# A change to a kernel

A Trainium2 kernel in raw Bass. Each change is traced through the code before it is run; then its result is given, and at the end why.

## The inputs

The reference program's inputs, by name, type and shape:

~~~text
x: float32 [16, 100, 512]
ctx_1024: float32 [16, 361, 256]
pos_1xS: int32 [1, 100]
mask_BxS_ik0: int32 [16, 100]
L0_xattn_ln_in_w: float32 [512]
L0_xattn_ln_post_attn_w: float32 [512]
L0_xattn_ln_post_cross_w: float32 [512]
L0_xattn_v_qkv: float32 [512, 1536]
L0_xattn_l_qkv: float32 [512, 1536]
L0_xattn_v_dense: float32 [512, 512]
L0_xattn_l_dense: float32 [512, 512]
L0_xattn_cq_w: float32 [512, 256]
L0_xattn_ckv_w: float32 [256, 512]
L0_xattn_cdense_w: float32 [256, 512]
L0_xattn_v_gate: float32 [512, 1376]
L0_xattn_v_up: float32 [512, 1376]
L0_xattn_v_down: float32 [1376, 512]
L0_xattn_l_gate: float32 [512, 1376]
L0_xattn_l_up: float32 [512, 1376]
L0_xattn_l_down: float32 [1376, 512]
L1_xattn_W_mem: float32 [512, 256]
L1_xattn_W_gate: float32 [512, 1024]
L1_xattn_b_gate: float32 [512]
L1_xattn_norm_w: float32 [512]
~~~

## The kernel

This version passes the check below. Parts that the changes do not touch are left out, as marked.

~~~python
from contextlib import ExitStack
import numpy as np
import concourse.bass as bass
from concourse import mybir
F32 = mybir.dt.float32
F32R = mybir.dt.float32r
BF16 = mybir.dt.bfloat16
I32 = mybir.dt.int32
ALU = mybir.AluOpType
ACT = mybir.ActivationFunctionType
AX_X = mybir.AxisListType.X
B, S, H = 16, 100, 512
N = B * S
# ... lines 14 to 48 left out
def build(nc, d, out):
# ... lines 50 to 52 left out
    def sem(name):
        n_sem[0] += 1
        stage_sems.append(nc.alloc_semaphore(name=f"{name}_{n_sem[0]}"))
        return stage_sems[-1]
# ... lines 57 to 63 left out
    with ctx:
# ... lines 65 to 73 left out
        with ExitStack() as st:
            big = sbuf(st, "big", [P, 2, IT * 2 * G], F32R)
            q_parts = big[:, 0, 0:4 * N].rearrange("p (k t b s) -> p k t b s", k=2, t=2, b=B)
            cctx = q_parts[:, :, 0, :, :].bitcast(F32)
            with ExitStack() as s1:
                q_rows = sbuf(s1, "q_rows", [P, KT, B, S])
                with ExitStack() as s2:
                    kv = sbuf(s2, "kv", [P, 2 * KT, B, S])
                    qkv_chain(nc, sem, sbuf, d, big, q_rows, kv, hT, is_v, con, wcol, flag, ps, ones)
                    end_stage()
                    self_attention(nc, sem, sbuf, d, q_rows, kv, ps, con, ident)
                    end_stage()
                dense_chain(nc, sem, sbuf, d, big, q_rows, q_parts, hT, is_v, con, wcol, flag, ps, ones)
                end_stage()
            cross_attention(nc, sem, sbuf, d, big, q_parts, cctx, ps, con, ident)
            end_stage()
            g_parts = mlp_chain(nc, sem, sbuf, d, hT, is_v, con, wcol, flag, big, ps, ones)
            end_stage()
            am = sbuf(st, "am", [P, 2, B, S])
            memory_attention(nc, sem, sbuf, d, g_parts, am, bank, con, ident)
            end_stage()
            tail_chain(nc, sem, sbuf, d, big, am, hT, con, wcol, ps, ones, out)
def wait_apart(eng, passed, sem, value):
    eng.wait_ge(sem, value)
    eng.sem_inc(passed, 1)
def qkv_chain(nc, sem, sbuf, d, big, q_rows, kv, hT, is_v, con, wcol, flag, ps, ones):
# ... lines 100 to 103 left out
    with ExitStack() as st:
# ... lines 105 to 121 left out
        for m, (h, n) in enumerate(tiles):
# ... lines 123 to 127 left out
        place = {u: (n % 8, n // 8 + 1) for n, u in enumerate(uses)}
# ... lines 129 to 137 left out
        (w_col_loaded, con_loaded, tok_loaded, pos_loaded, step, hot_ready, masks_ready, copied, w_apart, w_high, w_low, w_used, masked, high, low, squared,
         summed, inverse, angles, swapped, sined, cosed) = (
            sem(n) for n in ("w_col_loaded", "con_loaded", "tok_loaded", "pos_loaded", "step", "hot_ready", "masks_ready", "copied", "w_apart", "w_high",
                             "w_low", "w_used", "masked", "high", "low", "squared", "summed", "inverse", "angles", "swapped", "sined",
                             "cosed"))
        x_loaded = [sem("x_loaded") for _ in range(NG)]
        w_loaded = [sem("w_loaded") for _ in range(4)]
        ready, taken = [sem("ready") for _ in range(8)], [sem("taken") for _ in range(8)]
# ... lines 146 to 166 left out
        with nc.Block() as block:
# ... lines 168 to 195 left out
            def _(pe):
# ... lines 197 to 201 left out
                def product(acc, j, e, s, kt, start, stop):
                    for i, (w, part) in enumerate(((whi, 0), (wlo, 0), (whi, 1))):
# ... lines 204 to 239 left out
                for m, (h, n) in enumerate(tiles):
# ... lines 241 to 257 left out
            def _(act):
# ... lines 259 to 299 left out
                for m, (h, n) in enumerate(tiles):
# ... lines 301 to 312 left out
            def _(pool):
# ... lines 314 to 348 left out
                for m, (h, n) in enumerate(tiles):
# ... lines 350 to 366 left out
            def _(dve):
# ... lines 368 to 388 left out
                def rotate(h, n):
                    m = rotated(h, n)
                    for s in range(2):
                        b, k = place["qkv", h, n, s]
                        dve.wait_ge(ready[b], k)
                        if m:
                            b0, k0 = place["qkv", *turning_tiles[m - 1], s]
                            dve.wait_ge(taken[b0], k0)
# ... lines 397 to 431 left out
                for m, (h, n) in enumerate(tiles):
# ... lines 433 to 446 left out
def self_attention(nc, sem, sbuf, d, q_rows, kv, ps, con, ident):
    T = NH // 4
    STEPS = 2 * B
    with ExitStack() as st:
# ... lines 451 to 460 left out
        (c_loaded, c_ready, v_turned, v_ready, scored, maxed, exped, inverted, normed, turned, copied, weighted, stored) = (
            sem(x) for x in ("c_loaded", "c_ready", "v_turned", "v_ready", "scored", "maxed", "exped", "inverted", "normed", "turned",
# ... lines 463 to 536 left out
                    act.activation(v[b % 2][:, :], vb[0:S, 0:H], ACT.Copy).then_inc(v_ready, 1)
                for s in range(STEPS):
                    exponents(s)
                    if s % 2:
                        keep_v(s // 2)
            @block.gpsimd
            def _(pool):
                for s in range(STEPS):
                    pool.wait_ge(inverted, s + 1)
                    pool.tensor_tensor(probs[s % 3][:, :, :], probs[s % 3][:, :, :], rden[s % 2][:, :].unsqueeze(2).to_broadcast([S, 2 * T, S]),
                                       ALU.mult).then_inc(normed, 1)
            @block.vector
            def _(dve):
                def row_max(s):
                    dve.wait_ge(scored, s + 1)
                    if s >= 2:
                        dve.wait_ge(exped, s - 1)
                    dve.tensor_reduce(neg_max[s % 2][:, :].rearrange("p (i t) -> p i t", i=2), scores(s).rearrange("p i (t k) -> p i t k", t=T),
                                      AX_X, ALU.max, negate=True).then_inc(maxed, 1)
                def invert(s):
                    dve.wait_ge(exped, s + 1)
                    if s >= 2:
                        dve.wait_ge(normed, s - 1)
                    dve.reciprocal(rden[s % 2][:, :], den[s % 2][:, :]).then_inc(inverted, 1)
                def copy_turned(s):
                    b = s // 2
                    dve.wait_ge(turned, s + 1)
                    if b >= 2:
                        dve.wait_ge(weighted, b - 1)
                    dve.tensor_copy(probs_t[b % 2][:, s % 2], ps[0:S, 4:6, 0:T * S]).then_inc(copied, 1)
                def store(b):
                    dve.wait_ge(weighted, b + 1)
                    dve.tensor_copy(q_rows[:, :, b, :], xb[:, 0:T * S].rearrange("p (t s) -> p t s", t=T)).then_inc(stored, 1)
                dve.wait_ge(c_loaded, 16)
                dve.tensor_copy(causal[:, :], causal_f.rearrange("p j k -> p (j k)")).then_inc(c_ready, 1)
                dve.tensor_copy(ident_b[:, :], ident[0:S, 0:S]).then_inc(c_ready, 1)
                for s in range(STEPS + 4):
                    if 0 <= s - 2 < STEPS:
                        invert(s - 2)
                    if 0 <= s - 3 < STEPS:
                        copy_turned(s - 3)
                    if s < STEPS:
                        row_max(s)
                    if s >= 5 and s % 2:
                        store((s - 5) // 2)
def cross_attention(nc, sem, sbuf, d, big, q_parts, cctx, ps, con, ident):
    MP = M + 1
    NP = NH // 2
    NQ = NH // 4
    KROWS = 3 * CHD
    STACK = 2 * KROWS
    FULL = STACK + 2
    AHEAD = 3
    FIRST = -14
    with ExitStack() as st:
        def many(n, name, shape, dt=F32):
            return [sbuf(st, f"{name}{i}", shape, dt) for i in range(n)]
        qd = nc.dram_tensor("cross_q", (B, 2, 3, P, S), F32R, kind="Internal").ap()
        kd = nc.dram_tensor("cross_k", (2, 2, 3, P, MP), F32R, kind="Internal").ap()
        od = nc.dram_tensor("cross_o", (P, 2, B, S), F32, kind="Internal").ap()
        w_kv = sbuf(st, "w_kv", [P, 2, 2 * CC])
        k_raw = w_kv[:, :, 0:MP]
        w_hi = sbuf(st, "w_hi", [P, 2, 2 * CC], F32R)
        w_lo = sbuf(st, "w_lo", [P, 2, 2 * CC], F32R)
        ctx_raw = many(2, "ctx_raw", [P, 2, MP])
        ctx_hi, ctx_lo = many(3, "ctx_hi", [P, 2, MP], F32R), many(3, "ctx_lo", [P, 2, MP], F32R)
        k_hi, k_lo = many(2, "k_hi", [P, 2, MP], F32R), many(2, "k_lo", [P, 2, MP], F32R)
        ks = [big[:, 1, i * NP * MP:(i + 1) * NP * MP].rearrange("p (h m) -> p h m", h=NP) for i in range(3)]
        qs = [big[:, 0, 4 * N:4 * N + 2 * NP * S].rearrange("p (t h s) -> p t h s", t=2, h=NP), *many(2, "qs", [P, 2, NP, S], F32R)]
        vs = many(3, "vs", [MK, MT, NH, 2 * CHD])
        neg_max = many(2, "neg_max", [S, 4])
        m_parts = many(2, "m_parts", [S, 4, 32], F32R)
        probs_t = many(2, "probs_t", [MK, MT, 4 * S])
        den, got = sbuf(st, "den", [P, NQ * S]), sbuf(st, "got", [P, NQ * S])
        nrm = [t[:, :] for t in many(2, "nrm", [P, NQ * S])]
        sc, st_ps, ob, mb, xb = ps[:, 0:2, :], ps[:, 2:5, :], ps[:, 5, :], ps[:, 6, :], ps[:, 7, :]
        (w_loaded, w_high, w_ready, ctx_high, ctx_low, x_ready, k_high, k_split, x_taken, scored, maxed, m_high, m_split, max_turned,
         max_placed, shifted, exped, weighted, out_taken, den_moved, inverted, normed, q_filled, k_filled, m_cleared, ones_set, back) = (
            sem(x) for x in ("w_loaded", "w_high", "w_ready", "ctx_high", "ctx_low", "x_ready", "k_high", "k_split", "x_taken", "scored",
                             "maxed", "m_high", "m_split", "max_turned", "max_placed", "shifted", "exped", "weighted", "out_taken",
# ... lines 617 to 623 stand in the diff
                b = (n + lag) // 4
                if n % 4 == phase and 0 <= b < B:
                    out.append((b, r))
            return sorted(out, key=lambda c: c[1])
        order = [c for n in range(FIRST, 4 * B) for c in chunks(n)]
        place = {c: i for i, c in enumerate(order)}
        def natural(w, kt):
            return w[:, kt, 0:CC].rearrange("c (e p d) -> c e d p", e=2, d=CHD)
        def turned(w, kt):
            return w[:, kt, 0:CC].rearrange("c (e d p) -> c e d p", e=2, d=CHD)
        def quad(n):
            return n // NQ, n % NQ
        with nc.Block() as block:
            @block.sync
            def _(sp):
                def load_context(b):
                    if b >= 2:
                        sp.wait_ge(ctx_low, b - 1)
                    sp.dma_start(ctx_raw[b % 2][:, :, :], d["ctx_t"][b]).then_inc(ctx_loaded[b % 2], 16)
# ... lines 643 to 650 stand in the diff
                        sp.wait_ge(k_stacked[(b - 2) % 3], 16 * ((b - 2) // 3 + 1))
# ... lines 652 to 658 stand in the diff
                        sp.dma_start(qs[b % 3][e * KROWS:e * KROWS + KROWS, e, :, :].bitcast(F32),
                                     qd[b, e].rearrange("k (d p) s -> (k d) p s", d=CHD).bitcast(F32)).then_inc(q_stacked[b % 3], 16)
                def stack_keys(b):
                    sp.wait_ge(k_written[b % 2], 48 * (b // 2 + 1))
                    if b >= 3:
                        sp.wait_ge(shifted, NQ * (b - 2))
                    sp.dma_start(ks[b % 3][0:STACK, :, :].bitcast(F32),
                                 kd[b % 2].rearrange("e k (d p) c -> (e k d) p c", d=CHD).bitcast(F32)).then_inc(k_stacked[b % 3], 16)
                def write_rows(b):
                    sp.wait_ge(normed, b + 1)
                    for j in range(4):
                        pp, e = j // 2, j % 2
                        to = od[:, e, b, :].rearrange("(q pp d) s -> pp d q s", pp=2, d=CHD)[pp]
                        sp.dma_start(to, nrm[b % 2][2 * CHD * j:2 * CHD * j + CHD].rearrange("d (q s) -> d q s", q=NQ)).then_inc(o_written[b % 2], 16)
                def fetch_rows(c):
                    for r in range(2):
                        sp.wait_ge(o_written[r], 64 * (2 * c + 2))
                    sp.dma_start(cctx[:, :, 4 * c:4 * c + 4, :], od[:, :, 4 * c:4 * c + 4, :]).then_inc(back, 16)
                sp.dma_start(w_kv[:, :, :], d["w_ckv"]).then_inc(w_loaded, 16)
# ... lines 678 to 698 stand in the diff
                            fetch_rows(b // 4 - 1)
                sp.wait_ge(back, 16 * (B // 4))
            @block.gpsimd
            def _(pool):
                for tile in qs:
                    pool.memset(tile[:, :, :, :].bitcast(F32), 0.0).then_inc(q_filled, 1)
                def split_context(b):
                    pool.wait_ge(ctx_high, b + 1)
                    pool.tensor_tensor(ctx_lo[b % 3][:, :, :], ctx_raw[b % 2][:, :, :], ctx_hi[b % 3][:, :, :].bitcast(F32),
                                       ALU.subtract).then_inc(ctx_low, 1)
                def take_keys(b, r):
                    pool.wait_ge(x_taken, place[b, r] + 1)
                    if b >= 2:
                        pool.wait_ge(k_written[b % 2], 48 * (b // 2))
                    pool.tensor_copy(k_hi[b % 2][:, r, :], k_raw[:, r, :]).then_inc(k_high, 1)
                    pool.wait_ge(k_high, 2 * b + r + 1)
                    pool.tensor_tensor(k_lo[b % 2][:, r, :], k_raw[:, r, :], k_hi[b % 2][:, r, :].bitcast(F32), ALU.subtract).then_inc(k_split, 1)
                def split_max(m):
                    if m == 0:
                        pool.wait_ge(m_cleared, 2)
                    pool.wait_ge(maxed, 2 * m + 2)
                    if m >= 2:
                        pool.wait_ge(max_turned, m - 1)
                    tile = m_parts[m % 2]
                    pool.tensor_copy(tile[:, :, 0], neg_max[m % 2][:, :]).then_inc(m_high, 1)
                    pool.wait_ge(m_high, m + 1)
                    pool.tensor_tensor(tile[:, :, 1], neg_max[m % 2][:, :], tile[:, :, 0].bitcast(F32), ALU.subtract).then_inc(m_split, 1)
                split_context(0)
                for n in range(FIRST, NQ * B):
                    if 0 <= n + AHEAD - 1 < NQ * B:
                        split_max(n + AHEAD - 1)
                    for b, r in chunks(n):
                        if r < 2:
                            take_keys(b, r)
                    if n % NQ == 0 and 1 <= n // NQ + 4 < B:
                        split_context(n // NQ + 4)
            @block.tensor
            def _(pe):
                def make(c):
# ... lines 738 to 743 stand in the diff
                    for kt in range(2):
                        for n, (w, x) in enumerate(((w_hi, hi), (w_lo, hi), (w_hi, lo))):
                            start, stop = kt == 0 and n == 0, kt == 1 and n == 2
                            if r < 2:
                                ins = pe.matmul(xb[:, 0:MP], w[:, kt, r * P:r * P + P], x[:, kt, :], start=start, stop=stop)
                            else:
                                m0 = (r - 2) * (MK - 1)
                                ins = pe.matmul(xb[0:MK, 0:CC], x[:, kt, m0:m0 + MK], w[:, kt, CC:2 * CC], start=start, stop=stop)
                    ins.then_inc(x_ready, 1)
                def score(m, pp):
                    b, q = quad(m)
                    if q == 0 and pp == 0:
                        pe.wait_ge(k_stacked[b % 3], 16 * (b // 3 + 1))
                        pe.wait_ge(q_stacked[b % 3], 32 * (b // 3 + 1))
                    pair = 2 * m + pp
                    if pair:
                        pe.wait_ge(maxed, pair)
                    p = 2 * q + pp
                    for e in range(2):
                        ins = pe.matmul(sc[0:S, e, 0:MP], qs[b % 3][0:STACK, e, p, :], ks[b % 3][0:STACK, p, :], start=True, stop=True)
                    ins.then_inc(scored, 1)
                def turn_max(m):
                    pe.wait_ge(m_split, m + 1)
                    if m:
                        pe.wait_ge(max_placed, m)
                    for j in range(4):
                        ins = pe.matmul(mb[STACK:P, j * S:j * S + S], m_parts[m % 2][:, j, :].bitcast(F32), ident[0:S, 0:S], start=True, stop=True)
                    ins.then_inc(max_turned, 1)
                def shift(n):
                    b, q = quad(n)
                    if n == 0:
                        pe.wait_ge(k_filled, 3)
                    pe.wait_ge(max_placed, n + 1)
                    if n:
                        pe.wait_ge(exped, n)
                    for pp in range(2):
                        p = 2 * q + pp
                        for kt in range(MT):
                            m0 = kt * (MK - 1)
                            ins = pe.matmul(st_ps[0:MK, kt, pp * 2 * S:pp * 2 * S + 2 * S], ks[b % 3][0:FULL, p, m0:m0 + MK],
                                            qs[b % 3][0:FULL, :, p, :], start=True, stop=True)
                    ins.then_inc(shifted, 1)
                def weigh(n):
                    b, q = quad(n)
                    if q == 0:
                        pe.wait_ge(x_taken, place[b, 4] + 1)
                        if b:
                            pe.wait_ge(out_taken, b)
                    if n == 0:
                        pe.wait_ge(ones_set, 3)
                    pe.wait_ge(exped, n + 1)
                    for kt in range(MT):
                        for j in range(4):
                            h = 2 * q + j // 2 + NP * (j % 2)
                            r0 = 2 * CHD * j
# ... lines 799 to 805 stand in the diff
                        score(m, 0)
                    if 0 <= n < NQ * B:
                        shift(n)
                    for c in todo[:1]:
                        make(c)
                    if 0 <= m < NQ * B:
                        score(m, 1)
                    if 0 <= m - 1 < NQ * B:
                        turn_max(m - 1)
                    if 0 <= n - 1 < NQ * B:
                        weigh(n - 1)
                    for c in todo[1:]:
                        make(c)
            @block.scalar
            def _(act):
                def split_context(b):
                    act.wait_ge(ctx_loaded[b % 2], 16 * (b // 2 + 1))
                    if b >= 3:
                        act.wait_ge(x_ready, place[b - 3, 4] + 1)
                    act.activation(ctx_hi[b % 3][:, :, :], ctx_raw[b % 2][:, :, :], ACT.Copy).then_inc(ctx_high, 1)
                def take_keys(b, r):
                    act.wait_ge(x_ready, place[b, r] + 1)
                    if b >= 1:
                        act.wait_ge(k_split, 2 * b + r - 1)
                    act.activation(k_raw[:, r, :], xb[:, 0:MP], ACT.Copy).then_inc(x_taken, 1)
                def exp(n):
                    act.wait_ge(shifted, n + 1)
                    if n >= 2:
                        act.wait_ge(weighted, n - 1)
                    act.activation(probs_t[n % 2][:, :, :], st_ps[0:MK, :, 0:4 * S], ACT.Exp).then_inc(exped, 1)
                def place_max(m):
                    b, q = quad(m)
                    act.wait_ge(max_turned, m + 1)
                    act.activation(qs[b % 3][STACK:FULL, :, 2 * q:2 * q + 2, :].rearrange("r e p s -> r p e s"),
                                   mb[STACK:FULL, 0:4 * S].rearrange("r (p e s) -> r p e s", p=2, e=2), ACT.Copy).then_inc(max_placed, 1)
                def take_out(b):
                    act.wait_ge(weighted, NQ * (b + 1))
                    if b:
                        act.wait_ge(normed, b)
                    act.activation(got[:, :], ob[:, 0:NQ * S], ACT.Copy).then_inc(out_taken, 1)
                def take_values(b, r):
                    act.wait_ge(x_ready, place[b, r] + 1)
                    if b >= 3:
                        act.wait_ge(weighted, NQ * (b - 2))
                    act.activation(vs[b % 3][:, r - 2, :, 0:CHD], xb[0:MK, 0:CC].rearrange("p (h e) -> p h e", h=NH), ACT.Copy,
                                   scale=con[0:MK, C_ROW + r - 2:C_ROW + r - 1]).then_inc(x_taken, 1)
                act.wait_ge(w_loaded, 16)
                for kt in range(2):
                    act.activation(turned(w_hi, kt), natural(w_kv, kt), ACT.Copy).then_inc(w_high, 1)
                act.activation(w_hi[:, :, CC:2 * CC], w_kv[:, :, CC:2 * CC], ACT.Copy).then_inc(w_high, 1)
                split_context(0)
                for n in range(FIRST, NQ * B + 2):
                    if n % NQ == 1 and 0 <= n // NQ - 1 < B:
                        take_out(n // NQ - 1)
                    if 0 <= n + 1 < NQ * B:
                        place_max(n + 1)
                    if 0 <= n < NQ * B:
                        exp(n)
                    for b, r in chunks(n):
                        if r < 2:
                            take_keys(b, r)
                        else:
                            take_values(b, r)
                    if n % NQ == 0 and 1 <= n // NQ + 4 < B:
                        split_context(n // NQ + 4)
            @block.vector
            def _(dve):
                def row_max(m, pp):
                    dve.wait_ge(scored, 2 * m + pp + 1)
                    if m >= 2 and pp == 0:
                        dve.wait_ge(m_split, m - 1)
                    dve.tensor_reduce(neg_max[m % 2][:, 2 * pp:2 * pp + 2], sc[0:S, :, 0:M], AX_X, ALU.max, negate=True).then_inc(maxed, 1)
                def move_den(b):
                    dve.wait_ge(out_taken, b + 1)
                    dve.stream_shuffle(den[:, :], got[:, :], [CHD + i % CHD for i in range(32)]).then_inc(den_moved, 1)
                def invert(b):
                    dve.wait_ge(den_moved, b + 1)
                    dve.reciprocal(den[:, :], den[:, :]).then_inc(inverted, 1)
                def normalise(b):
                    dve.wait_ge(inverted, b + 1)
                    if b >= 2:
                        dve.wait_ge(o_written[b % 2], 64 * (b // 2))
                    dve.tensor_tensor(nrm[b % 2], got[:, :], den[:, :], ALU.mult).then_inc(normed, 1)
                dve.wait_ge(w_high, 3)
                for kt in range(2):
                    dve.tensor_tensor(turned(w_lo, kt), natural(w_kv, kt), turned(w_hi, kt).bitcast(F32), ALU.subtract).then_inc(w_ready, 1)
                dve.tensor_tensor(w_lo[:, :, CC:2 * CC], w_kv[:, :, CC:2 * CC], w_hi[:, :, CC:2 * CC].bitcast(F32), ALU.subtract).then_inc(w_ready, 1)
                for tile in m_parts:
                    dve.memset(tile[:, :, :].bitcast(F32), 0.0).then_inc(m_cleared, 1)
                for tile in ks:
                    dve.memset(tile[STACK:P, :, :].bitcast(F32), 1.0).then_inc(k_filled, 1)
                for tile in vs:
                    dve.tensor_copy(tile[:, :, :, CHD:2 * CHD],
                                    con[0:MK, C_ROW:C_ROW + MT].unsqueeze(2).unsqueeze(3).to_broadcast([MK, MT, NH, CHD])).then_inc(ones_set, 1)
                for n in range(FIRST, NQ * B + 3):
                    m, b = n + AHEAD, n // NQ
                    if n % NQ == 2 and 0 <= b - 1 < B:
                        normalise(b - 1)
                    if 0 <= m < NQ * B:
                        row_max(m, 0)
                    if n % NQ == 1 and 0 <= b - 1 < B:
                        move_den(b - 1)
                    if 0 <= m < NQ * B:
                        row_max(m, 1)
                    if n % NQ == 1 and 0 <= b - 1 < B:
                        invert(b - 1)
def mlp_chain(nc, sem, sbuf, d, hT, is_v, con, wcol, flag, big, ps, ones):
# ... lines 913 to 915 left out
    with ExitStack() as st:
# ... lines 917 to 919 left out
        language = sem("language")
# ... lines 921 to 936 left out
        index = {r[:4]: j for j, r in enumerate(ring)}
# ... lines 938 to 952 left out
        place = {u: (n % 8, n // 8 + 1) for n, u in enumerate(uses)}
# ... lines 954 to 969 left out
        number = {q: n for n, q in enumerate(pieces)}
        made_by = {q: sum(r[0] == "gu" for r in pieces[:n]) for n, q in enumerate(pieces)}
# ... lines 972 to 980 left out
        w_high, w_low_v, w_low_p, w_used, made, high, low_v, low_p, squared, s_added, inverse, silu_done, scaled, act_high, act_low, \
            parted, added, stored_high = (
                sem(n) for n in ("w_high", "w_low_v", "w_low_p", "w_used", "made", "high", "low_v", "low_p", "squared", "s_added",
                                 "inverse", "silu_done", "scaled", "act_high", "act_low", "parted", "added", "stored_high"))
        w_loaded = [sem("w_loaded") for _ in range(2)]
        ready, taken = [sem("ready") for _ in range(8)], [sem("taken") for _ in range(8)]
# ... lines 987 to 1018 left out
        with nc.Block() as block:
            @block.sync
            def _(sp):
                for j, r in enumerate(ring):
# ... lines 1023 to 1028 left out
            def _(pe):
# ... lines 1030 to 1037 left out
                def products(acc, j, c0, hi, lo, cols, kts, start, stop, await_pieces=None):
                    ins = None
                    for kt in kts:
# ... lines 1041 to 1043 left out
                        for n, (w, v) in enumerate(((whi, hi), (wlo, hi), (whi, lo))):
# ... lines 1045 to 1075 left out
                def down(h, i):
                    for part, kts in enumerate((range(CUT), range(CUT, IT))):
# ... lines 1078 to 1243 left out
            def _(dve):
# ... lines 1245 to 1318 left out
                def finish(k, h, i, part):
# ... lines 1320 to 1332 left out
                    for n, q in enumerate(todo):
# ... lines 1334 to 1352 left out
def dense_chain(nc, sem, sbuf, d, big, ctx, q_parts, hT, is_v, con, wcol, flag, ps, ones):
    RB = KT * P
    SCALE = 1.0 / float(np.sqrt(CHD))
    SLOTS = 8
    bank = [ps[:, i, 0:G] for i in range(8)]
    with ExitStack() as st:
# ... lines 1359 to 1367 left out
        order = {turn: n for n, turn in enumerate(turns)}
# ... lines 1369 to 1373 left out
        place = {u: (n % 8, n // 8 + 1) for n, u in enumerate(uses)}
        language, vision, queries = (0, 2, 4, 6), (1, 3, 5, 7), (8, 9)
        loads = [language[0], language[1], language[2], language[3], queries[0], queries[1], *vision]
        slot = {j: (n, 1) for n, j in enumerate(loads[:SLOTS])}
        slot.update({vision[2]: (slot[queries[0]][0], 2), vision[3]: (slot[queries[1]][0], 2)})
        split = {j: n + 1 for n, j in enumerate(loads)}
        w_high, w_low, w_apart, high_u, low_u, masked, high_c, low_c, squared, summed, inverse, q_high, q_low = (
            sem(n) for n in ("w_high", "w_low", "w_apart", "high_u", "low_u", "masked", "high_c", "low_c", "squared", "summed", "inverse",
                             "q_high", "q_low"))
        w_loaded = [sem("w_loaded") for _ in range(SLOTS)]
        ready, taken = [sem("ready") for _ in range(8)], [sem("taken") for _ in range(8)]
# ... lines 1385 to 1397 left out
        def query(g, n, part):
            return q_parts[:, n, part, :, g * GP:g * GP + GP]
# ... lines 1400 to 1404 left out
        with nc.Block() as block:
            @block.sync
            def _(sp):
                for j in loads:
                    s, m = slot[j]
# ... lines 1410 to 1413 left out
                for s in range(SLOTS):
                    sp.wait_ge(w_loaded[s], 16 * sum(slot[j][0] == s for j in loads))
            @block.tensor
            def _(pe):
# ... lines 1418 to 1423 left out
                def product(acc, j, kt, hi, lo, start, stop):
                    for i, (w, v) in enumerate(((whi, hi), (wlo, hi), (whi, lo))):
# ... lines 1426 to 1465 left out
            def _(act):
                def split_high(j):
                    s, m = slot[j]
# ... lines 1469 to 1542 left out
            def _(dve):
                def split_low(j):
                    s = slot[j][0]
# ... lines 1546 to 1551 left out
                def set_apart(n):
                    (s, m), l = slot[vision[n]], slot[language[n]][0]
# ... lines 1554 to 1619 left out
def memory_attention(nc, sem, sbuf, d, g_parts, am, bank, con, ident):
    MP = M + 1
    with ExitStack() as st:
# ... lines 1623 to 1630 left out
        loaded, mem_loaded = [sem("loaded"), sem("loaded")], [sem("mem_loaded"), sem("mem_loaded")]
        high, low, g_ready, scored, maxed, exped, turned, copied, weighted, inverted, normed, rows_turned, stored, passed = (
            sem(x) for x in ("high", "low", "g_ready", "scored", "maxed", "exped", "turned", "copied", "weighted", "inverted", "normed",
                             "rows_turned", "stored", "passed"))
        with nc.Block() as block:
# ... lines 1636 to 1671 left out
            def _(pe):
                def score(c, r):
# ... lines 1674 to 1677 left out
                    for kt in range(2):
                        for n, (part, m) in enumerate(((0, hi), (1, hi), (0, lo))):
# ... lines 1680 to 1767 left out
def tail_chain(nc, sem, sbuf, d, big, am, hT, con, wcol, ps, ones, out):
    RB = 2 * KT * P
    bank = [ps[:, i, 0:G] for i in range(8)]
    with ExitStack() as st:
# ... lines 1772 to 1779 left out
        (w_high, w_low, a_high, a_low, h_high, h_low, m_high, copied, opened, gated, fused, squared, s_added, inverse, scaled) = (
            sem(n) for n in ("w_high", "w_low", "a_high", "a_low", "h_high", "h_low", "m_high", "copied", "opened", "gated", "fused",
                             "squared", "s_added", "inverse", "scaled"))
        w_loaded = [sem("w_loaded") for _ in range(2)]
        stored = sem("stored")
        ready, taken = [sem("ready") for _ in range(8)], [sem("taken") for _ in range(8)]
# ... lines 1786 to 1793 left out
        place = {u: (n % 8, n // 8 + 1) for n, u in enumerate(uses)}
# ... lines 1795 to 1803 left out
        with nc.Block() as block:
# ... lines 1805 to 1818 left out
            def _(pe):
# ... lines 1820 to 1824 left out
                def context(g):
                    for n in range(KT):
                        acc = open_bank(("context", g, n))
                        for kt in range(2):
# ... lines 1829 to 1831 left out
                            for i, (w, part) in enumerate(((whi, 0), (wlo, 0), (whi, 1))):
# ... lines 1833 to 1838 left out
                def gates(g):
                    for n in range(KT):
# ... lines 1841 to 1843 left out
                        for kt in range(2 * KT):
# ... lines 1845 to 1851 left out
                            for i, (w, part) in enumerate(((whi, 0), (wlo, 0), (whi, 1))):
# ... lines 1853 to 2045 left out
~~~

## The check

Each version is built for the chip and then run in the instruction-level simulator with its race detector on. The run must end, and the outputs must be finite and agree with the reference within bounds. A version can fail by a data race, a semaphore race, a deadlock, NaN or inf, wrong values, a read of memory that it has not written, or a refusal by the build. The simulator fills memory that was never written with NaN and refuses most reads of bytes that still belong to an earlier tile.

## Change 1, to the kernel above

~~~diff
--- before.py
+++ after.py
@@ -617,7 +617,9 @@
                              "den_moved", "inverted", "normed", "q_filled", "k_filled", "m_cleared", "ones_set", "back"))
         ctx_loaded, k_written, o_written = ([sem(f"{x}{i}") for i in range(2)] for x in ("ctx_loaded", "k_written", "o_written"))
         k_stacked, q_stacked = ([sem(f"{x}{i}") for i in range(3)] for x in ("k_stacked", "q_stacked"))
-        q_written = [sem(f"q_written{i}") for i in range(B // 4)]
+        q_written = [sem(f"q_written{i}") for i in range(B // 4 + 1)]
+        runs = [(0, 1), (1, 4), (4, 8), (8, 12), (12, 16)]
+        run_of = {b: r for r, (b0, b1) in enumerate(runs) for b in range(b0, b1)}
         def chunks(n):
             out = []
             for r, (lag, phase) in enumerate(((14, 2), (12, 0), (7, 1), (5, 3), (5, 3))):
@@ -643,8 +645,9 @@
                 def write_queries(c):
                     for e in range(2):
                         for slot, part in enumerate((0, 0, 1)):
-                            sp.dma_start(qd[4 * c:4 * c + 4, e, slot].rearrange("b r s -> r b s").bitcast(F32),
-                                         q_parts[:, e, part, 4 * c:4 * c + 4, :].bitcast(F32)).then_inc(q_written[c], 16)
+                            b0, b1 = runs[c]
+                            sp.dma_start(qd[b0:b1, e, slot].rearrange("b r s -> r b s").bitcast(F32),
+                                         q_parts[:, e, part, b0:b1, :].bitcast(F32)).then_inc(q_written[c], 16)
                 def write_keys(b):
                     sp.wait_ge(k_split, 2 * b + 2)
                     if b >= 2:
@@ -652,7 +655,7 @@
                     for slot, tile in enumerate((k_hi, k_lo, k_hi)):
                         sp.dma_start(kd[b % 2, :, slot].rearrange("e r c -> r e c").bitcast(F32), tile[b % 2][:, :, :].bitcast(F32)).then_inc(k_written[b % 2], 16)
                 def stack_queries(b):
-                    sp.wait_ge(q_written[b // 4], 96)
+                    sp.wait_ge(q_written[run_of[b]], 96)
                     if b >= 3:
                         sp.wait_ge(shifted, NQ * (b - 2))
                     for e in range(2):
@@ -678,21 +681,24 @@
                 load_context(0)
                 load_context(1)
                 write_queries(0)
-                for b in range(3):
-                    sp.wait_ge(q_filled, b + 1)
-                    stack_queries(b)
+                sp.wait_ge(q_filled, 1)
+                stack_queries(0)
+                write_queries(1)
                 for n in range(FIRST, NQ * B + 2):
                     b, phase = n // NQ, n % NQ
+                    if phase == 2 and 0 <= b + 3 < B:
+                        write_keys(b + 3)
                     if phase == 2 and 2 <= b + 6 < B:
                         load_context(b + 6)
-                    if phase == 2 and 0 <= b + 3 < B:
-                        write_keys(b + 3)
                     if phase == 0 and 0 <= b + 2 < B:
                         stack_keys(b + 2)
+                    if phase == 0 and b in (-2, -1):
+                        sp.wait_ge(q_filled, b + 4)
+                        stack_queries(b + 3)
                     if phase == 0 and 3 <= b + 2 < B:
                         stack_queries(b + 2)
-                    if phase == 3 and b in (-3, -1, 3):
-                        write_queries({-3: 1, -1: 2, 3: 3}[b])
+                    if phase == 3 and b in (-1, 3, 7):
+                        write_queries({-1: 2, 3: 3, 7: 4}[b])
                     if phase == 1 and 0 <= b - 1 < B:
                         write_rows(b - 1)
                         if b % 4 == 0:
@@ -738,6 +744,8 @@
                     b, r = c
                     if r == 0:
                         pe.wait_ge(ctx_low, b + 1)
+                    if c == (0, 2):
+                        pe.wait_ge(w_ready, 3)
                     if place[c]:
                         pe.wait_ge(x_taken, place[c])
                     hi, lo = ctx_hi[b % 3], ctx_lo[b % 3]
@@ -799,7 +807,7 @@
                             ins = pe.matmul(ob[r0:r0 + 2 * CHD, q * S:q * S + S], vs[b % 3][:, kt, h, :],
                                             probs_t[n % 2][:, kt, j * S:j * S + S], start=kt == 0, stop=kt == MT - 1)
                     ins.then_inc(weighted, 1)
-                pe.wait_ge(w_ready, 3)
+                pe.wait_ge(w_ready, 2)
                 for n in range(FIRST, NQ * B + 1):
                     m, todo = n + AHEAD, chunks(n)
                     if 0 <= m < NQ * B:
~~~

### Trace

1. The hunks, in order.
 a. `q_written` grows from 4 to 5 semaphores; `runs` and `run_of` are new.
 b. `write_queries(c)` copies batches `b0:b1` of `q_parts` into `qd`.
 c. `stack_queries` waits on `q_written[run_of[b]]`.
 d. The sync prologue issues runs 0 and 1 and stacks batch 0 only. In the loop `write_keys` goes before `load_context`, batches 1 and 2 are stacked at b = -2 and -1, and runs 2 to 4 are issued at b = -1, 3, 7.
 e. `make` gains `pe.wait_ge(w_ready, 3)` at `c == (0, 2)`.
 f. The opening PE wait on `w_ready` falls from 3 to 2. It touches `w_lo`, `w_hi` and, through whatever follows the PE, `w_kv`.

2. Constants. `[CHD + i % CHD for i in range(32)]` and `r0 = 2 * CHD * j` with j up to 3 in 128 partitions fit CHD = 16. Key weights are `r * P:r * P + P` for r in 0, 1 inside `0:CC`, so CC = 256, NH = 16, NQ = 4, NP = 8, STACK = 96 and FULL = 98.

3. Runs (a, b, c). Each run issues 2 × 3 = 6 DMAs of 16, which is 96, the value waited for. Run 0 covers batch 0, run 1 covers 1..3, then 4..7, 8..11 and 12..15; every batch is written once. Five semaphores serve five runs, and each wait needs the full total, so no partial count can satisfy it. The slice `qd[0:1, ...]` keeps its b axis, so the rearrange holds.

4. Are queries stacked before their run is issued? Batch 0 is stacked after run 0 in the prologue. At n = -8 (b = -2) batch 1 and at n = -4 batch 2 follow run 1. Batch 3 comes at n = 4 and uses run 1. Run 2 goes out at n = -1 and batch 4 is stacked at n = 8. Run 3 goes out at n = 15 and batch 8 is stacked at n = 24. Run 4 goes out at n = 31 and batch 12 is stacked at n = 40. No batch is stacked twice: the two conditions give {1, 2} and {3..15}. Closed.

5. The fills. `qs[1]` and `qs[2]` are zeroed by Pool with `q_filled` 2 and 3. The new waits `b + 4` are 2 for b = -2 and 3 for b = -1, and the stacks are batches 1 and 2. `place_max` writes rows 96:98 of those tiles only after `max_turned`, which follows a score that waited on `q_stacked`; the order through the fill remains.

6. Does `fetch_rows` overwrite queries still being copied out? `cctx` is part 0 of `q_parts`. `fetch_rows(0)` is issued at b = 4 over batches 0..3; the sync queue has by then waited `q_written[0]` and `q_written[1]` in `stack_queries(0)` and `(1)`. `fetch_rows(1)` at b = 8 follows the wait on run 2 at n = 8; `fetch_rows(2)` at b = 12 follows run 3 at n = 24; `fetch_rows(3)` follows run 4. Runs end on multiples of 4, so no run straddles a fetch.

7. Could the exchanged `write_keys` and `load_context` block? At n = -14 only `load_context(2)` is issued; it needs `ctx_low` 1. At n = -10 `write_keys(0)` needs `k_split` 2, that is chunks (0,0) at PE step -14 and (0,1) at -12, which need context 0 only. Then `load_context(3)` needs `ctx_low` 2, given by Pool at its step -12. At n = -2 `write_keys(2)` needs chunks (2,0) at -6 and (2,1) at -4, with context 2 loaded at n = -14. In a middle trip, n = 4b + 2, it needs chunks from 4b - 2 and 4b, and context b + 3 was loaded long before. No cycle appears. Scoring first occurs at PE step -3 and needs `k_stacked[0]` from n = -8 and `q_stacked[0]`.

8. The weaker PE wait (f), first for `w_lo`. Vector issues `w_ready` 1 and 2 after `turned(w_lo, 0)` and `turned(w_lo, 1)`, columns 0:256, and 3 after columns 256:512. The key chunks read `w[:, kt, r * P:r * P + P]`, columns below 256, so 2 covers them. `w_hi` is complete because Vector waited `w_high` 3 before any of these. The first value chunk in `order` is (0,2) at n = -7, and every later value chunk follows it on the PE, so hunk e covers columns 256:512. Closed for the matmul operands.

9. What else stood behind the old value 3? Vector's third subtraction reads `w_kv[:, :, CC:2 * CC]`. The same tile has another name: `k_raw = w_kv[:, :, 0:MP]`, and Scalar writes `act.activation(k_raw[:, r, :], xb[:, 0:MP], ACT.Copy)`. Its waits for (0,0) are `x_ready` ≥ 1 and, since b = 0, nothing on `k_split`. `x_ready` 1 comes from PE's `make((0, 0))`, which now has waited `ctx_low` 1 and `w_ready` 2. Formerly the chain was third subtraction, `w_ready` 3, PE, `x_ready`, Scalar write. Now it covers only the first two subtractions.

10. Is there another order from the third subtraction to that write? `ctx_low` comes from Pool, after `ctx_high` from Scalar after `ctx_loaded`; none passes through Vector. `x_taken` is not waited on for place 0. Scalar's own earlier `w_kv` reads produce `w_high` and go the wrong way. Nothing orders Vector's read before Scalar's write.

11. Do the bytes overlap? The read is columns 256:512 of both kt halves; the write is columns 0:MP of half r. They overlap if MP = M + 1 exceeds 256. M's definition is left out, so it is bounded from the printed lines. Value chunks are r = 2, 3, 4 with scale columns `C_ROW + r - 2`, and Scalar's Exp takes all three banks of `st_ps = ps[:, 2:5, :]` into `probs_t`, whose middle dimension is MT, so MT = 3. Tiles step by MK - 1 with MK at most 128. Two tiles would reach 2 × 127 + 1 = 255 columns, so a third is needed just when M is at least 256, which makes MP at least 257. The three tiles must also fit: 3(MK - 1) + 1 is M or MP, and values such as M = 300 with MK = 101 satisfy it. A smaller M split in three for no reason would escape, but nothing printed suggests it. With MP ≥ 257 the first key copy overwrites column 256 and beyond of `w_kv[:, 0]`.

12. In time, the third subtraction may well finish while PE does its six matmuls, so values could be right. A margin is not an order, though: the Trainium skill states that engines run in parallel and synchronize only through semaphores, and that unsynced concurrent access to one memory is a real hazard. The race detector checks the missing order.

13. Weighing. The sync queue rearrangement holds in counts, fills and progress, and the value weights are guarded by hunk e. The lowered `w_ready` wait drops the protection of `w_kv` columns 256:MP, which Scalar reuses as `k_raw` while Vector may still read them. The forecast is a data race between the third `w_lo` subtraction and the first `take_keys`; the remaining doubt is the unprinted M.

Verdict before the run: it fails with a data race (chance of passing: 15 in 100).

### Result

The version failed with a data race.

~~~text
RaceCondition: Single-core race (core 0)
WRITE(w_kv_162) without proper synchronization with prior op READ(w_kv_162) which is DVE instruction #391, but this WRITE is only synchronized with DVE instructions through #390.
Prior Instruction I-10098 : DVE TensorTensor out=[dt.float32r@w_lo_164_set+256:[[1024, 128], [512, 2], [1, 256]]] in=[dt.float32@w_kv_162_set+256:[[1024, 128], [512, 2], [1, 256]], dt.float32@w_hi_163_set+256:[[1024, 128], [512, 2], [1, 256]]] op=AluOpType.subtract  update:S[w_ready_194]++1
Current Instruction I-9457 : ACT Activation wait:S[x_ready_197]>=1 out=[dt.float32@w_kv_162_set:[[1024, 128], [1, 362]]] in=[dt.float32@ps_set+3584:[[4096, 128], [1, 362]], 0, 1, 0] func=ActivationFunctionType.Copy  update:S[x_taken_200]++1
~~~

## Trying a fix

Step 9 found this: DVE #391 is the third `w_lo` subtraction, reading `w_kv` from column 256; the Scalar write is `take_keys(0, 0)`, 362 columns wide, so MP = 362. `x_ready` 1 now carries only #390. Scalar itself must await `w_ready` 3; PE can keep 2.

~~~diff
--- before.py
+++ after.py
@@ -836,4 +836,6 @@
                     if b >= 1:
                         act.wait_ge(k_split, 2 * b + r - 1)
+                    if (b, r) == (0, 0):
+                        act.wait_ge(w_ready, 3)
                     act.activation(k_raw[:, r, :], xb[:, 0:MP], ACT.Copy).then_inc(x_taken, 1)
                 def exp(n):
~~~

The first write of `k_raw` now follows all three subtractions, and every later one follows it on Scalar. No cycle arises: the subtractions need only `w_high` 3, which Scalar supplied earlier, and `w_ready` totals exactly 3. PE still begins key products at 2. The remaining risk is a second fault hidden behind this one in the rearranged sync queue; its counts and order held in the trace, so a pass is likely. Chance of passing: 90 in 100.

The patched version passed the check.

The run confirms that Scalar's wait for `w_ready` 3 closes the reported race and that no second fault stops the check; the patched version was not run on a chip. The patch cures the fault and keeps the PE's opening wait at 2. It gives up the overlap of Scalar's first key copy with Vector's third subtraction. Since the PE waits for `x_taken` 1 before its second chunk, only its first key chunk can still run before that subtraction is done. The sync queue's hunks passed together and were not tested singly.

## Why change 1 failed

Bytes of a tile may be overwritten under another name only after the last reader of those bytes has finished, and a semaphore passed on by a third engine vouches for no more of the first engine's work than that third engine waited for. In the passing kernel the PE's wait for 3 gave this order. The new wait at `c == (0, 2)` comes after batch 0's key chunks: it guards the PE's own read of `w_lo` but comes too late for Scalar's first write of `k_raw`.

By the Trainium skill's overview, engines synchronize only through semaphores and unsynced access to one memory is a real hazard, so a chip is exposed: a late read would put wrong values in the value half of `w_lo`. Whether timing would ever allow it was not tested.

The trace in hindsight. The forecast was right. Steps 9 and 10 decided it, and both hold.

Step 11 had to infer MP because M is left out. It argued MP ≥ 257 from the three value tiles; the message prints 362, which settles that doubt, and its example M = 300 was only an illustration. CC = 256 in step 2, likewise inferred, is confirmed by the read's offset and count.

The patched version keeps the reordered sync queue and the five runs, and its pass agrees with the conclusions of steps 3 to 7. One sentence of step 6 is false: "Runs end on multiples of 4" does not hold for run 0, which is `(0, 1)`. Its conclusion stands, because no run crosses a multiple of 4 and `fetch_rows(0)` comes after the waits on both run 0 and run 1.

To carry over. When a semaphore wait is lowered or moved later, list every later read or write that relied on it, directly or through another engine, including writes to the producer's input tile under a second name, and not just the reads of the producer's output.
